# A change to a kernel

A Trainium2 kernel in raw Bass. Each change is traced through the code before it is run; then its result is given, and at the end why.

## The inputs

From the reference program:

~~~python
kernel_name = 'mk_seq_postln_d1_jaxref_r4_f42767'
_drawn_inputs = setup_inputs
def setup_inputs(seed: int=0):
    np.random.seed(seed)
    _w = jnp.asarray
    def _L0_attn_setup():
        import jax, jax.numpy as jnp
        import numpy as np
        from jax import lax
        H = 16
        MB = 16
        LR = 1.0
        ROPE_BASE = 10000.0
        LN_EPS = 1e-05
        def _rotate_half(u):
            u1, u2 = jnp.split(u, 2, axis=-1)
            return jnp.concatenate([-u2, u1], axis=-1)
        key = jax.random.key(seed)
        ks = jax.random.split(key, 4)
        B, S, D = (4, 1024, 512)
        x = jax.random.normal(ks[0], (B, S, D), dtype=jnp.float32)
        scale = 1.0 / np.sqrt(D)
        Wk = jax.random.normal(ks[1], (D, D), dtype=jnp.float32) * scale
        Wv = jax.random.normal(ks[2], (D, D), dtype=jnp.float32) * scale
        Wo = jax.random.normal(ks[3], (D, D), dtype=jnp.float32) * scale
        ln_gamma = jnp.ones((D,), dtype=jnp.float32)
        ln_beta = jnp.zeros((D,), dtype=jnp.float32)
        return {'x': x, 'Wk': Wk, 'Wv': Wv, 'Wo': Wo, 'ln_gamma': ln_gamma, 'ln_beta': ln_beta}
    _L0_attn_in = _L0_attn_setup()
    def _L0_ffn_setup():
        import jax, jax.numpy as jnp
        import numpy as np
        HIDDEN = 512
        INTER = 1408
        B, S = (2, 512)
        def _ternary(key, shape):
            return jax.random.randint(key, shape, -1, 2).astype(jnp.float32)
        key = jax.random.key(seed)
        ks = jax.random.split(key, 7)
        x = jax.random.normal(ks[0], (B, S, HIDDEN), dtype=jnp.float32)
        gate_w = _ternary(ks[1], (INTER, HIDDEN))
        up_w = _ternary(ks[2], (INTER, HIDDEN))
        down_w = _ternary(ks[3], (HIDDEN, INTER))
        gate_s = jax.random.uniform(ks[4], (INTER,), minval=0.01, maxval=0.1, dtype=jnp.float32)
        up_s = jax.random.uniform(ks[5], (INTER,), minval=0.01, maxval=0.1, dtype=jnp.float32)
        down_s = jax.random.uniform(ks[6], (HIDDEN,), minval=0.01, maxval=0.1, dtype=jnp.float32)
        return {'x': x, 'gate_w': gate_w, 'up_w': up_w, 'down_w': down_w, 'gate_s': gate_s, 'up_s': up_s, 'down_s': down_s}
    _L0_ffn_in = _L0_ffn_setup()
    _d = {'L0_attn_x': _L0_attn_in['x'], 'L0_attn_Wk': _L0_attn_in['Wk'], 'L0_attn_Wv': _L0_attn_in['Wv'], 'L0_attn_Wo': _L0_attn_in['Wo'], 'L0_attn_ln_gamma': _L0_attn_in['ln_gamma'], 'L0_attn_ln_beta': _L0_attn_in['ln_beta'], 'L0_ffn_gate_w': _L0_ffn_in['gate_w'], 'L0_ffn_up_w': _L0_ffn_in['up_w'], 'L0_ffn_down_w': _L0_ffn_in['down_w'], 'L0_ffn_gate_s': _L0_ffn_in['gate_s'], 'L0_ffn_up_s': _L0_ffn_in['up_s'], 'L0_ffn_down_s': _L0_ffn_in['down_s']}
    _x0 = _d['L0_attn_x']
    _d['L0_attn_x'] = jax.random.normal(jax.random.fold_in(jax.random.key(seed), 1), (2, 4096, 512), dtype=_x0.dtype)
    del _x0
    return _d
def setup_inputs(seed=0):
    import zlib
    import numpy as np
    out = dict(_drawn_inputs(seed))
    spreads = {'L0_attn_ln_gamma': (1.0, 0.2), 'L0_attn_ln_beta': (0.0, 0.1)}
    factors = {}
    for name, (base, spread) in spreads.items():
        noise = np.random.default_rng([zlib.crc32(name.encode()), seed]).standard_normal(out[name].shape)
        drawn = base * np.exp(spread * noise) if base else spread * noise
        out[name] = jnp.asarray(drawn.astype(out[name].dtype))
    for name, factor in factors.items():
        out[name] = (out[name] * factor).astype(out[name].dtype)
    return out
~~~

## The kernel

This version passes the check below. Parts that the changes do not touch are left out, as marked.

~~~python
from contextlib import ExitStack
import numpy as np
import concourse.bass as bass
from concourse import mybir
F32 = mybir.dt.float32
F32R = mybir.dt.float32r
I32 = mybir.dt.int32
U16 = mybir.dt.uint16
ACT = mybir.ActivationFunctionType
ALU = mybir.AluOpType
AX = mybir.AxisListType
P = 128
BATCH, SEQ, DM = 2, 4096, 512
HEAD = 32
MB = 16
NC = DM // P
NG = BATCH * NC
HQ = P // HEAD
NT = SEQ // P
NS = P // MB
INTER = 1408
NM = INTER // P
TOK = BATCH * P
RING = 3
SLOTS = 2 * NS
FFN_SLOT = 14
EARLY_GU, LATE_GU = {14: 0, 15: 1}, {0: 2, 2: 3, 3: 4, 5: 5, 7: 6, 8: 7, 9: 8, 10: 9, 11: 10}
EARLY_DOWN, LATE_DOWN = {15: 0}, {0: 1, 2: 2, 3: 3, 5: 4, 8: 5, 9: 6, 10: 7, 11: 8, 12: 9, 13: 10}
EARLY_HIGH, LATE_HIGH = {15: 0}, {0: 1, 1: 2, 3: 3, 4: 4, 6: 5, 8: 6, 9: 7, 10: 8, 11: 9, 12: 10}
EARLY_LOW, LATE_LOW = {15: 0}, {0: 1, 1: 2, 3: 3, 4: 4, 6: 5, 8: 6, 9: 7, 10: 8, 11: 9, 12: 10}
WEIGHED = {(1, 9): (0,), (1, 11): (1,), (1, 13): (2,), (1, 15): (3,), (2, 1): (4, 5), (2, 3): (6, 7), (2, 5): (8,),
           (2, 9): (9, 10), (2, 10): (11,)}
PARTS = 4
EARLY_TICKS = 3
HALF_UNITS = {1: (0, 2), 2: (2, NC)}
LN_EPS = 1e-5
STEP = 2.0 / (MB * HEAD)
assert STEP == 2.0 ** -8 and NG * MB == P
def within(n):
    return 0 <= n < NT
def build(nc, xT, x, wkT, wvT, woT, gamma, beta, gwT, uwT, dwT, gs, us, ds_row, rope, ident, ident_rep, out):
    with ExitStack() as ctx:
        def sb(name, shape, dt=F32):
            return ctx.enter_context(nc.sbuf_tensor(name, shape, dt))
        def sem(name):
            return ctx.enter_context(nc.semaphore(name))
        k_scr = nc.dram_tensor("k_scr", [BATCH, P, DM], F32, kind="Internal").ap()
        v_scr = nc.dram_tensor("v_scr", [BATCH, P, DM], F32, kind="Internal").ap()
        z_scr = nc.dram_tensor("z_scr", [NS, P, 2, P], F32, kind="Internal").ap()
        kT_scr = nc.dram_tensor("kT_scr", [HQ, HEAD, HQ, NG, HEAD], F32, kind="Internal").ap()
        zT_scr = nc.dram_tensor("zT_scr", [HQ, HEAD, HQ, NG, HEAD], F32, kind="Internal").ap()
        x1T_scr = nc.dram_tensor("x1T_scr", [HQ, HEAD, HQ, NG, HEAD], F32, kind="Internal").ap()
        gw_scr = nc.dram_tensor("gw_scr", [PARTS, DM, INTER // PARTS], F32, kind="Internal").ap()
        uw_scr = nc.dram_tensor("uw_scr", [PARTS, DM, INTER // PARTS], F32, kind="Internal").ap()
        dw_scr = nc.dram_tensor("dw_scr", [INTER, DM], F32, kind="Internal").ap()
# ... lines 56 to 62 left out
        PIECES = [(w, c, c + 1) for w in (gw, uw) for c in range(NC)] + [(dw, c, min(c + 3, NM)) for c in range(0, NM, 3)]
# ... lines 64 to 69 left out
        ln_beta = sb("ln_beta", [P, NC])
        eye = sb("eye", [P, P])
# ... lines 72 to 76 left out
        k_sin = sb("k_sin", [P, DM])
        v_tok = [sb("v_tok", [P, DM]), k_sin]
        k_rows = sb("k_rows", [P, NS, P])
        v_rows = sb("v_rows", [P, NS, 2, P])
        kT = sb("kT", [P, HQ, NG, HEAD])
        k_cols = sb("k_cols", [P, HQ, NG, 2, 2 * MB])
        err = sb("err", [P, NG // 2, HQ, HEAD])
        state = sb("state", [P, NG, 2 * HEAD])
        eye_rep = k_rows[:, 0:2, :].rearrange("p i (g e) -> p (i g) e", e=HEAD)
        z_tok = sb("z_tok", [P, BATCH, DM])
        x_tok = sb("x_tok", [P, BATCH, DM])
        x1_tok = [sb(f"x1_tok{i}", [P, BATCH, DM]) for i in range(2)]
        turned = sb("turned", [P, HQ, NG, HEAD])
        landed = sb("landed", [P, HQ, NG, HEAD])
        x1_hi = sb("x1_hi", [P, NC, BATCH, P], F32R)
# ... lines 92 to 97 left out
        moments = sb("moments", [P, 3, BATCH, 2])
        var_eps = sb("var_eps", [P, 3, BATCH])
        spare = sb("spare", [P, 1])
        rstd = sb("rstd", [P, 3, BATCH])
        def bank(name):
            return ctx.enter_context(nc.psum_tensor(name, [P, 512], F32))
        def bank_pair(name):
            return ctx.enter_context(nc.psum_tensor(name, [P, 2, 512], F32))
        state_acc = bank_pair("state_acc")
        z_acc = bank_pair("z_acc")
        gu_acc = bank("gu_acc")
        down_acc = [bank("down_acc0"), bank("down_acc1")]
        work = bank("work")
        wk_in = sem("wk_in")
        wv_in = sem("wv_in")
        wo_in = sem("wo_in")
# ... lines 114 to 122 left out
        small_in = sem("small_in")
        zeroed = sem("zeroed")
# ... lines 125 to 134 left out
        v_stored = sem("v_stored")
        rows_in = [sem("rows_in0"), sem("rows_in1")]
        k_turned = sem("k_turned")
        kT_stored = sem("kT_stored")
        kT_in = sem("kT_in")
        k_cols_ready = sem("k_cols_ready")
        state_begun = sem("state_begun")
        z_done = sem("z_done")
        z_saved = sem("z_saved")
        err_ready = sem("err_ready")
        state_added = sem("state_added")
        state_ready = sem("state_ready")
        z_stored = sem("z_stored")
# ... lines 148 to 179 left out
        def run(tick):
            for t in range(-1, NT + 4):
                tick(t)
        def k_bank(n, b):
            return down_acc[0] if n == 0 and b == 1 else work
        def v_bank(n, b):
            return (gu_acc, down_acc[1])[b] if n == 0 else work
# ... lines 187 to 193 left out
        def _(sp):
            def load_x_fm(n):
                if n >= 1:
                    sp.wait_ge(x_low, 2 * n)
                for b in range(BATCH):
                    sp.dma_start(x_fm[:, :, b, :],
                                 xT[:, b, rows(n)].rearrange("(c p) t -> p c t", p=P)).then_inc(x_fm_in, 16)
                if n >= 2:
                    sp.wait_ge(k_mul, 6 * (n - 1))
                sp.dma_start(rot[n % 2][:], rope[rows(n), :].rearrange("t (a d) -> t a d", a=2)
                             ).then_inc(rot_in[n % 2], 16)
            def store_z(n, i0, i1):
                if i0 == 0 and n >= 1:
                    sp.wait_ge(zn_turned, 2 * n)
                sp.wait_ge(z_saved, NS * n + i1)
                sp.dma_start(z_scr[i0:i1].rearrange("i p q c -> p i q c"), v_rows[:, i0:i1]).then_inc(z_stored, 16)
            def load_z(n, i0, i1, stored):
                sp.wait_ge(z_stored, 48 * n + stored)
# ... lines 212 to 216 left out
            def load_rows(scr, half, b):
                i0 = half * NS // 2
                for hg in range(NC):
                    g = b * NC + hg
                    r = slice(g * MB, (g + 1) * MB)
                    place = k_rows[r] if scr is k_scr else v_rows[r, :, g % 2, :]
                    sp.dma_start(place[:, i0:i0 + NS // 2, :],
                                 scr[b, i0 * MB:i0 * MB + P // 2, hg * P:(hg + 1) * P]
                                 .rearrange("(i t) c -> t i c", t=MB)).then_inc(rows_in[half], 16)
            def load_k_half0(n):
                sp.wait_ge(k_stored, 16 * (n + 1))
                if n == 0:
                    sp.wait_ge(state_begun, 2 * HQ)
                else:
                    sp.wait_ge(state_added, 4 * NS * (n - 1) + 2 * NS)
                for b in range(BATCH):
                    load_rows(k_scr, 0, b)
            def load_v_half0(n, b):
                sp.wait_ge(v_stored, 32 * n + 32)
                if n >= 1:
                    sp.wait_ge(state_added, 4 * NS * (n - 1) + 2 * NS)
                    sp.wait_ge(z_stored, 48 * (n - 1) + 16)
                load_rows(v_scr, 0, b)
            def load_k_half1(n):
                if n >= 1:
                    sp.wait_ge(state_added, 4 * NS * n)
                for b in range(BATCH):
                    load_rows(k_scr, 1, b)
# ... lines 245 to 302 left out
            for c in range(NC):
                sp.dma_start(x1_tok[c // 2][:, c % 2, :], wkT[c * P:(c + 1) * P, :]).then_inc(wk_in, 16)
            load_x_fm(0)
            for c in range(NC):
                sp.dma_start((x_tok, z_tok)[c // 2][:, c % 2, :], wvT[c * P:(c + 1) * P, :]).then_inc(wv_in, 16)
            for dst, src in ((gate_scale, gs), (up_scale, us), (down_scale, ds_row), (ln_gamma, gamma),
                             (ln_beta, beta), (eye, ident)):
                sp.dma_start(dst[:], src).then_inc(small_in, 16)
            sp.dma_start(eye_rep, ident_rep.rearrange("p (g e) -> p g e", g=NG)).then_inc(small_in, 16)
            sp.wait_ge(w_low, NC)
            for c in range(NC):
                sp.dma_start(x1_tok[c // 2][:, c % 2, :], woT[c * P:(c + 1) * P, :]).then_inc(wo_in, 16)
            sp.wait_ge(zeroed, 5)
            def tick(t):
                sc, o, y = t - 1, t - 2, t - 4
                if within(sc):
                    load_k_half1(sc)
                if within(y):
                    sp.wait_ge(y_ready, 2 * y + 2)
                    sp.dma_start(out[:, rows(y), :].rearrange("b t f -> t b f"), y_tok[:]).then_inc(out_stored, 16)
                if within(sc):
                    load_v_half1(sc)
                if within(o):
                    load_x(o)
                if within(t):
                    store_v(t, 0)
                if within(o):
                    store_znT(o)
                if within(t):
                    store_k(t)
                if within(o):
                    load_znT(o)
                if within(t):
                    store_v(t, 1)
                if within(sc):
                    store_z(sc, 0, NS // 2)
                if within(t) and t >= 1:
                    store_kT(t)
                if within(sc):
                    load_z(sc, 0, NS // 2, 16)
                if within(t) and t >= 1:
                    load_kT(t)
                if within(t):
                    load_k_half0(t)
                if within(o):
                    store_x1T(o)
                if within(t):
                    load_v_half0(t, 0)
                if within(o):
                    load_x1T(o)
                if within(t):
                    load_v_half0(t, 1)
                if within(t + 2):
                    load_x_fm(t + 2)
                if within(sc):
                    store_z(sc, NS // 2, NS - 1)
                    load_z(sc, NS // 2, NS - 1, 32)
                    store_z(sc, NS - 1, NS)
                    load_z(sc, NS - 1, NS, 48)
            run(tick)
            sp.wait_ge(out_stored, 16 * NT)
        @block.gpsimd
        def _(pool):
            for buf in (v_rows, k_cols, err, state):
                pool.memset(buf[:], 0.0).then_inc(zeroed, 1)
            pool.memset(neg_half[:], -0.5).then_inc(zeroed, 1)
            pool.wait_ge(zeroed, 5)
            def inverse_root(norm, n):
                pool.wait_ge(var_done[norm], n + 1)
                pool.tensor_tensor(rstd[:, norm, :], var_eps[:, norm, :], neg_half[:], ALU.pow
                                   ).then_inc(rstd_done[norm], 1)
            def add_rotated(n, b):
                pool.wait_ge(k_mul, 6 * n + 3 * b + 3)
                pool.tensor_tensor(k_tok[:, b, :], k_tok[:, b, :], k_sin[:], ALU.add).then_inc(k_ready, 1)
            def copy_k_cols(n, half):
                if half == 0:
                    pool.wait_ge(kT_in, 16 * (n + 1))
                if n >= 1:
                    pool.wait_ge(z_done, 4 * NS * (n - 1) + 2 * NS * (half + 1))
                a = slice(half * HQ // 2, (half + 1) * HQ // 2)
                for p in range(2):
                    dst = k_cols[:, a, :, :, p * MB:(p + 1) * MB].rearrange("p a (q o) i t -> p o (a q) i t", o=2)[:, p]
                    src = kT[:, a].rearrange("p a (q o) (i t) -> p o (a q) i t", o=2, t=MB)[:, p]
                    pool.tensor_copy(dst, src).then_inc(k_cols_ready, 1)
            def low_hid(n, m):
                pool.wait_ge(hid_hi_ready, NM * n + m + 1)
                pool.tensor_tensor(hid_lo[m % RING][:], hid[m % 2][:], hid_hi[m % RING][:].bitcast(F32),
                                   ALU.subtract).then_inc(hid_lo_ready, 1)
            def add_residual(n, b):
                pool.wait_ge(y_scaled, 2 * n + b + 1)
                pool.tensor_tensor(y_tok[:, b, :], y_tok[:, b, :], x1_tok[n % 2][:, b, :], ALU.add
                                   ).then_inc(y_added, 1)
            def add_bias(n, b):
                if b == 0:
                    if n == 0:
                        pool.wait_ge(bias_ready, 1)
                    pool.wait_ge(x_tok_in, 16 * (n + 1))
                pool.tensor_tensor(x_tok[:, b, :], x_tok[:, b, :], o_bias[:], ALU.add).then_inc(x_biased, 1)
            def tick(t):
                sc, o, f1, f2, y = t - 1, t - 2, t - 2, t - 3, t - 3
                for s in range(SLOTS):
                    if within(sc) and s == 2:
                        copy_k_cols(sc, 1)
                    if within(t) and s == 10:
                        copy_k_cols(t, 0)
                    if within(o) and s == 9:
                        inverse_root(1, o)
                    if within(f2) and s in LATE_LOW:
                        low_hid(f2, LATE_LOW[s])
                    if within(f1) and s in EARLY_LOW:
                        low_hid(f1, EARLY_LOW[s])
                    if within(o) and s == 1:
                        inverse_root(0, o)
                    if within(t) and s == 3:
                        add_rotated(t, 1)
                    if within(o) and s == 4:
                        add_bias(o, 0)
                        add_bias(o, 1)
                    if within(t + 1) and s == 13:
                        add_rotated(t + 1, 0)
                    if within(y) and s == 14:
                        add_residual(y, 0)
                        add_residual(y, 1)
                    if within(y) and s == 15:
                        inverse_root(2, y)
                    if t == 2 and s == 11:
                        pool.wait_ge(low_half_max, len(PIECES) + 1)
                        pool.partition_all_reduce(low_most[:], low_half[:, len(PIECES):], P,
                                                  bass.bass_isa.ReduceOp.max).then_inc(low_half_known, 1)
            run(tick)
        @block.scalar
        def _(act):
            def copy_state():
                for h in range(HQ):
                    q = slice(h * HEAD, (h + 1) * HEAD)
                    e = slice(h % 2 * HEAD, (h % 2 + 1) * HEAD)
                    act.activation(state[q, :, e].rearrange("p (r g) e -> p r g e", r=2),
                                   state_acc[q, :, 0:P].rearrange("p r (g e) -> p r g e", e=HEAD),
                                   ACT.Copy, scale=-STEP).then_inc(state_ready, 1)
            def high_part(w, stage, c):
                act.activation(w[0][:, c, :], stage[c // 2][:, c % 2, :], ACT.Copy).then_inc(w_high, 1)
            def save_z(n, i):
                act.wait_ge(err_ready, 4 * NS * n + 4 * i + 4)
                act.activation(v_rows[:, i].rearrange("p a (r c) -> p a r c", r=2),
                               z_acc[:, :, 0:P].rearrange("p r (a c) -> p a r c", a=2), ACT.Copy
                               ).then_inc(z_saved, 1)
            def keep_state(n, i):
                act.wait_ge(state_added, 4 * NS * n + 4 * i + 4)
                copy_state()
            def gate(n, m):
                act.wait_ge(gu_done, NM * n + m + 1)
                if m >= 2:
                    act.wait_ge(hid_lo_ready, NM * n + m - 1)
                elif n >= 1:
                    act.wait_ge(hid_lo_ready, NM * n)
                act.activation(hid[m % 2][:], gu_acc[:, 0:TOK], ACT.Silu, scale=gate_scale[:, m:m + 1]
                               ).then_inc(silu_done, 1)
            def high_hid(n, m):
                act.wait_ge(hid_ready, NM * n + m + 1)
                if m >= RING:
                    act.wait_ge(down_done, NM * n + m - RING + 1)
                elif n >= 1:
                    act.wait_ge(down_done, NM * n + min(m - 1, 0))
                act.activation(hid_hi[m % RING][:], hid[m % 2][:], ACT.Copy).then_inc(hid_hi_ready, 1)
            def copy_v(n, b):
                act.wait_ge(v_projected, 2 * n + b + 1)
                if b == 0 and n >= 1:
                    act.wait_ge(v_stored, 32 * n)
                if b == 1:
                    act.wait_ge(k_ready, 2 * n + 2)
                act.activation(v_tok[b][:], v_bank(n, b)[:], ACT.Copy).then_inc(v_ready, 1)
            def high_zn(n, b):
                if b == 0:
                    act.wait_ge(znT_in, 16 * (n + 1))
                if within(n + 2):
                    act.wait_ge(v_projected, 2 * (n + 2) + b + 1)
                else:
                    act.wait_ge(o_done, 2 * (n - 1) + b + 1)
                act.activation(token_blocks(fm[0], b), by_token(landed, b), ACT.Copy).then_inc(zn_high, 1)
# ... lines 482 to 494 left out
            def copy_ffn(i):
                if i < 2:
                    act.dma_start((gw_scr, uw_scr)[i], (gwT, uwT)[i].rearrange("r (k n) -> k r n", k=PARTS)
                                  ).then_inc(ffn_copied[i], 16)
                else:
                    act.dma_start(dw_scr.rearrange("(c p) n -> p c n", p=P), dwT.rearrange("(c p) n -> p c n", p=P)
                                  ).then_inc(ffn_copied[i], 16)
            def load_ffn(i, c0=0, c1=NC):
                act.wait_ge(ffn_copied[i], 16)
                if i < 2:
                    for c in range(c0, c1):
                        act.dma_start((gw, uw)[i][:, c, :].bitcast(F32).rearrange("p (k n) -> p k n", k=PARTS),
                                      (gw_scr, uw_scr)[i][:, rows(c)].rearrange("k p n -> p k n")
                                      ).then_inc(ffn_in[i], 16)
                else:
                    act.dma_start(dw[:].bitcast(F32), dw_scr.rearrange("(c p) n -> p c n", p=P)).then_inc(ffn_in[i], 16)
            def turn_first_k():
                act.wait_ge(k_turned, 2)
                for a in range(HQ):
                    act.dma_start(kT_scr[:, :, a].rearrange("h d g t -> d h (g t)"),
                                  turned[a * HEAD:(a + 1) * HEAD].rearrange("d h g t -> d h (g t)")).then_inc(kT_stored, 16)
                act.wait_ge(kT_stored, 64)
                act.dma_start(kT[:].rearrange("p a g t -> p (a g t)"),
                              kT_scr.rearrange("h d a g t -> (h d) (a g t)")).then_inc(kT_in, 16)
# ... lines 519 to 521 left out
            def tick(t):
                sc, o, f1, f2 = t - 1, t - 2, t - 2, t - 3
                for s in range(SLOTS):
                    if within(t) and s == 5:
                        copy_v(t, 1)
                    if within(sc) and s == 14:
                        save_z(sc, s // 2)
                    if within(f2) and s in LATE_HIGH:
                        high_hid(f2, LATE_HIGH[s])
                    if within(f1) and s in EARLY_HIGH:
                        high_hid(f1, EARLY_HIGH[s])
                    if within(sc) and s % 2 == 1:
                        keep_state(sc, s // 2)
                    if within(o) and s == 5:
                        high_zn(o, 0)
                    if within(t + 1) and s == 15:
                        copy_v(t + 1, 0)
                    if within(f2) and s in LATE_GU:
                        gate(f2, LATE_GU[s])
# ... lines 541 to 551 left out
                    if t == -1 and s == 10:
                        act.wait_ge(wv_in, 16 * NC)
                        for c in range(NC):
                            high_part(wv, (x_tok, z_tok), c)
                        copy_ffn(0)
                    if t == 0 and s == 9:
                        act.wait_ge(zeroed, 5)
                        act.wait_ge(state_begun, 2 * HQ)
                        copy_state()
                        turn_first_k()
                        copy_ffn(1)
                        copy_ffn(2)
                        for c in range(NC):
                            act.wait_ge(wo_scaled, c + 1)
                            high_part(wo, x1_tok, c)
                        act.wait_ge(small_in, 16 * 7)
                    if t == 1 and s in (1, 3):
                        load_ffn(0, s - 1, s + 1)
                    if t == 1 and s in (9, 11):
                        load_ffn(1, s - 9, s - 7)
                    if t == 1 and s == 13:
                        load_ffn(2)
            run(tick)
        @block.tensor
        def _(pe):
            def begin_state():
                pe.wait_ge(small_in, 16 * 7)
                pe.wait_ge(zeroed, 5)
                for r in range(2):
                    for h in range(HQ):
                        q = slice(h * HEAD, (h + 1) * HEAD)
                        pe.matmul(state_acc[q, r, 0:P], lhsT=eye[:, q],
                                  rhs=eye_rep[:, r * NG // 2:(r + 1) * NG // 2, :], start=True, stop=False,
                                  skip_group_check=True, tile_position=(0, h * HEAD)).then_inc(state_begun, 1)
            def find_bias():
                pe.wait_ge(wo_in, 16 * NC)
                pe.wait_ge(k_mul, 6)
                for c in range(NC):
                    mm = pe.matmul(down_acc[0][:], lhsT=ln_beta[:, c:c + 1].to_broadcast([P, P]),
                                   rhs=x1_tok[c // 2][:, c % 2, :], start=(c == 0), stop=(c == NC - 1))
                mm.then_inc(bias_done, 1)
            def scan_z(n, i):
                if i % (NS // 2) == 0:
                    pe.wait_ge(k_cols_ready, 4 * n + (2 if i == 0 else 4))
                pe.wait_ge(state_ready, 4 * NS * n + 4 * i + 4)
                if i >= 1 or n >= 1:
                    pe.wait_ge(z_saved, NS * n + i)
                for odd in range(2):
                    for r in range(2):
                        k = slice(r * P // 2, (r + 1) * P // 2)
                        for j in range(NG // 2):
                            g = 2 * j + odd
                            mm = pe.matmul(z_acc[j * HEAD:(j + 1) * HEAD, r, odd * 2 * HEAD:(odd + 1) * 2 * HEAD],
                                           lhsT=k_cols[k, i // 2, g, i % 2, :], rhs=state[k, g, :], start=True, stop=True,
                                           skip_group_check=True, tile_position=(r * P // 2, j * HEAD))
                            if odd and r:
                                mm.then_inc(z_done, 1)
            def scan_state(n, i):
                if i % (NS // 2) == 0:
                    pe.wait_ge(rows_in[i // (NS // 2)], 256 * (n + 1))
                pe.wait_ge(err_ready, 4 * NS * n + 4 * i + 4)
                for r in range(2):
                    k = slice(r * P // 2, (r + 1) * P // 2)
                    for h in range(HQ):
                        q = slice(h * HEAD, (h + 1) * HEAD)
                        mm = pe.matmul(state_acc[q, r, 0:P], lhsT=k_rows[k, i, q], rhs=err[k, :, h, :],
                                       start=False, stop=False, skip_group_check=True,
                                       tile_position=(r * P // 2, h * HEAD))
                        if r:
                            mm.then_inc(state_added, 1)
            def project(b, w, done, c0=0, c1=NC, split=None, acc=work):
                for c in range(c0, c1):
                    if split is not None:
                        pe.wait_ge(w_low, split + c + 1)
                    for k, (p_x, p_w) in enumerate(((0, 0), (0, 1), (1, 0))):
                        mm = pe.matmul(acc[:], lhsT=fm[p_x][:, c, b, :], rhs=w[p_w][:, c, :],
                                       start=(c == 0 and k == 0), stop=(c == NC - 1 and k == 2))
                if c1 == NC:
                    mm.then_inc(done, 1)
            def gate_up(n, m, dt):
                if m == 0:
                    pe.wait_ge(x1_lo_ready, 2 * n + 2)
                if m >= 1 or n >= 1:
                    pe.wait_ge(hid_ready, NM * n + m)
                for k, w in enumerate((gw, uw)):
                    for c in range(NC):
                        for part in (x1_hi, x1_lo):
                            mm = pe.matmul(gu_acc[:, k * TOK:(k + 1) * TOK],
                                           lhsT=w[:, c, m * P:(m + 1) * P].bitcast(dt), rhs=part[:, c].bitcast(dt),
                                           start=(c == 0 and part is x1_hi), stop=(c == NC - 1 and part is x1_lo))
                mm.then_inc(gu_done, 1)
            def down(n, m, dt):
                pe.wait_ge(hid_lo_ready, NM * n + m + 1)
# ... lines 645 to 652 left out
            def project_k(n, b, c0, c1):
                if c0 == 0:
                    pe.wait_ge(x_low, 2 * n + b + 1)
                    if n >= 1 and b == 1:
                        pe.wait_ge(v_ready, 2 * n + 1)
                    elif n >= 3:
                        pe.wait_ge(o_added, 2 * (n - 2))
                    elif n >= 1:
                        pe.wait_ge(v_ready, 2 * n)
                project(b, wk, k_projected, c0, c1, split=0 if n == 0 and b == 0 else None, acc=k_bank(n, b))
# ... lines 663 to 679 left out
            def tick(t, ffn_dt=None, first=0, last=SLOTS):
                sc, o, f1, f2 = t - 1, t - 2, t - 2, t - 3
                for s in range(first, last):
                    if within(sc):
                        if s % 2 == 0:
                            scan_z(sc, s // 2)
                        else:
                            scan_state(sc, s // 2)
                    if within(f2) and s in LATE_GU:
                        gate_up(f2, LATE_GU[s], ffn_dt)
                    if within(f1) and s in EARLY_GU:
                        gate_up(f1, EARLY_GU[s], ffn_dt)
                    if t == 0 and s == 0:
                        begin_state()
                    if within(t) and t >= EARLY_TICKS and s == 1:
                        project_k(t, 1, 0, NC)
                    if within(t) and t >= EARLY_TICKS and s == 4:
                        project_v(t, 1, 0, NC)
                    if within(t) and t < EARLY_TICKS and s in (1, 2):
                        project_k(t, 1, *HALF_UNITS[s])
                    if within(t) and t < EARLY_TICKS and s in (4, 5):
                        project_v(t, 1, *HALF_UNITS[s - 3])
                    if t == 0 and s == 5:
                        find_bias()
                    if within(o) and s in (6, 7):
                        project_o(o, s - 6)
                    if within(t + 1) and t >= EARLY_TICKS and s == 12:
                        project_k(t + 1, 0, 0, NC)
                    if within(t + 1) and t < EARLY_TICKS and s in (11, 12):
                        project_k(t + 1, 0, *HALF_UNITS[s - 10])
                    if within(f2) and s in LATE_DOWN:
                        down(f2, LATE_DOWN[s], ffn_dt)
                    if within(f1) and s in EARLY_DOWN:
                        down(f1, EARLY_DOWN[s], ffn_dt)
                    if within(t + 1) and s in (13, 14):
                        c = 3 if t >= EARLY_TICKS else 2
                        project_v(t + 1, 0, *((0, c), (c, NC))[s - 13])
# ... lines 717 to 731 left out
        def _(dve):
# ... lines 733 to 769 left out
            def low_part(w, stage, c, first):
                dve.wait_ge(w_high, first + c + 1)
                dve.tensor_tensor(w[1][:, c, :], stage[c // 2][:, c % 2, :], w[0][:, c, :].bitcast(F32),
                                  ALU.subtract).then_inc(w_low, 1)
            def rotate(n, b):
                dve.wait_ge(k_projected, 2 * n + b + 1)
# ... lines 776 to 787 left out
                dve.tensor_tensor(k_tok[:, b, :].rearrange("p (h d) -> p h d", d=HEAD),
                                  acc[:].rearrange("p (h d) -> p h d", d=HEAD),
                                  rot[n % 2][:, 0:1, :].to_broadcast([P, heads, HEAD]), ALU.mult).then_inc(k_mul, 1)
                for a in range(2):
                    table = rot[n % 2][:, 1:2, a * HEAD // 2:(a + 1) * HEAD // 2]
                    dve.tensor_tensor(k_si[:, :, a, :], k_in[:, :, 1 - a, :],
                                      table.to_broadcast([P, heads, HEAD // 2]), ALU.mult).then_inc(k_mul, 1)
            def scan_err(n, i):
                if i % (NS // 2) == 0:
                    dve.wait_ge(rows_in[i // (NS // 2)], 256 * (n + 1))
                for j in range(NG // 2):
                    q = slice(j * HEAD, (j + 1) * HEAD)
                    g = j % 2 * 2
                    dve.wait_ge(z_done, 4 * NS * n + 4 * i + j + 1)
                    dve.tensor_tensor(err[q, g:g + 2, :, :].rearrange("p a (r h) e -> p a r (h e)", r=2),
                                      z_acc[q, :, 0:P].rearrange("p r (a c) -> p a r c", a=2),
                                      v_rows[q, i].rearrange("p a (r c) -> p a r c", r=2),
                                      ALU.subtract).then_inc(err_ready, 1)
            def scale_hid(n, m):
                dve.wait_ge(silu_done, NM * n + m + 1)
                dve.scalar_tensor_tensor(hid[m % 2][:], gu_acc[:, TOK:2 * TOK], up_scale[:, m:m + 1], hid[m % 2][:],
                                         ALU.mult, ALU.mult).then_inc(hid_ready, 1)
            def scale_y(n):
                if within(n + 1):
# ... lines 812 to 815 left out
                for b in range(BATCH):
                    dve.tensor_tensor(y_tok[:, b, :], down_acc[b][:], down_scale[:], ALU.mult).then_inc(y_scaled, 1)
            def low_zn(n, b):
                dve.wait_ge(zn_high, 2 * n + b + 1)
                dve.tensor_tensor(token_blocks(fm[1], b), by_token(landed, b),
                                  token_blocks(fm[0], b).bitcast(F32), ALU.subtract).then_inc(zn_low, 1)
            def add_o(n, b):
                dve.wait_ge(x_biased, 2 * n + b + 1)
                dve.wait_ge(o_done, 2 * n + b + 1)
                dve.tensor_tensor(x_tok[:, b, :], work[:], x_tok[:, b, :], ALU.add).then_inc(o_added, 1)
            def low_x(n, b):
                dve.wait_ge(x_high, 2 * n + b + 1)
                dve.tensor_tensor(fm[1][:, :, b, :], x_fm[:, :, b, :], fm[0][:, :, b, :].bitcast(F32),
                                  ALU.subtract).then_inc(x_low, 1)
            def low_x1(n, b):
                dve.wait_ge(x1_hi_ready, 2 * n + b + 1)
                dve.tensor_tensor(token_blocks(x1_lo, b), by_token(landed, b),
                                  token_blocks(x1_hi, b).bitcast(F32), ALU.subtract).then_inc(x1_lo_ready, 1)
            def weigh(piece):
                w, c0, c1 = PIECES[piece]
                dve.wait_ge(ffn_in[piece // NC], 16 * NC if piece < 2 * NC else 16)
                dve.tensor_reduce(low_half[:, piece:piece + 1],
                                  w[:, c0:c1, :].rearrange("p c n -> p (c n)").bitcast(U16)[:, 0::2],
                                  AX.X, ALU.max).then_inc(low_half_max, 1)
            for c in range(NC):
                low_part(wk, x1_tok, c, 0)
            def tick(t):
                sc, o, f1, f2 = t - 1, t - 2, t - 2, t - 3
                yd, yn = t - 3, t - 4
                for s in range(SLOTS):
                    if within(o) and s in (7, 8):
                        add_o(o, s - 7)
                    if within(sc) and s % 2 == 0:
                        scan_err(sc, s // 2)
                    if within(o) and s in (7, 8):
                        dve.wait_ge(o_added, 2 * o + s - 6)
                        stats_of(1, s - 7, x_tok)
# ... lines 853 to 900 left out
                        low_zn(o, 1)
                    if within(t + 1) and s == 7:
                        low_x(t + 1, 0)
                    if t == -1 and s == 12:
                        for c in range(NC):
                            low_part(wv, (x_tok, z_tok), c, NC)
                        dve.wait_ge(zeroed, 5)
                    if t == 0 and s == 8:
                        dve.wait_ge(small_in, 16 * 7)
                        dve.wait_ge(bias_done, 1)
                        dve.tensor_copy(o_bias[:], down_acc[0][:]).then_inc(bias_ready, 1)
                        for c in range(NC):
                            w = x1_tok[c // 2][:, c % 2, :]
                            dve.tensor_scalar(w, w, ln_gamma[:, c:c + 1], None, ALU.mult).then_inc(wo_scaled, 1)
                        for c in range(NC):
                            low_part(wo, x1_tok, c, 2 * NC)
# ... lines 917 to 922 left out
            run(tick)
def rope_table():
    inv = np.float32(1.0) / np.power(np.float32(10000.0), np.arange(0, HEAD, 2, dtype=np.float32) / np.float32(HEAD))
    freqs = np.arange(SEQ, dtype=np.float32)[:, None] * inv.astype(np.float32)[None, :]
    cos, sin = np.cos(freqs), np.sin(freqs)
    return np.concatenate([cos, cos, -sin, sin], axis=1).astype(np.float32)
def kernel(L0_attn_x, L0_attn_Wk, L0_attn_Wv, L0_attn_Wo, L0_attn_ln_gamma, L0_attn_ln_beta, L0_ffn_gate_w,
           L0_ffn_up_w, L0_ffn_down_w, L0_ffn_gate_s, L0_ffn_up_s, L0_ffn_down_s):
    import concourse.bacc as bacc
    from concourse.bass_utils import run_bass_kernel_spmd
    x = np.asarray(L0_attn_x)
    eye = np.eye(P, dtype=np.float32)
    eye_rep = np.zeros((P, NG, HEAD), np.float32)
    for p in range(P):
        eye_rep[p, :, p % HEAD] = -1.0 / STEP
    arrays = {
        "xT": x.transpose(2, 0, 1), "x": x,
        "wkT": np.asarray(L0_attn_Wk).T, "wvT": np.asarray(L0_attn_Wv).T, "woT": np.asarray(L0_attn_Wo).T,
        "gamma": np.asarray(L0_attn_ln_gamma).reshape(NC, P).T, "beta": np.asarray(L0_attn_ln_beta).reshape(NC, P).T,
        "gwT": np.asarray(L0_ffn_gate_w).T, "uwT": np.asarray(L0_ffn_up_w).T, "dwT": np.asarray(L0_ffn_down_w).T,
        "gs": np.asarray(L0_ffn_gate_s).reshape(NM, P).T, "us": np.asarray(L0_ffn_up_s).reshape(NM, P).T,
        "ds_row": np.broadcast_to(np.asarray(L0_ffn_down_s), (P, DM)),
        "rope": rope_table(), "ident": eye, "ident_rep": eye_rep.reshape(P, NG * HEAD),
    }
    arrays = {k: np.ascontiguousarray(v) for k, v in arrays.items()}
    nc = bacc.Bacc("TRN2", target_bir_lowering=False, num_devices=1)
    aps = [nc.dram_tensor(k, v.shape, F32, kind="ExternalInput").ap() for k, v in arrays.items()]
    aps.append(nc.dram_tensor("out", [BATCH, SEQ, DM], F32, kind="ExternalOutput").ap())
    build(nc, *aps)
# ... lines 952 to 954 left out
~~~

## The check

Each version is built for the chip and then run in the instruction-level simulator with its race detector on. The run must end, and the outputs must be finite and agree with the reference within bounds. A version can fail by a data race, a semaphore race, a deadlock, NaN or inf, wrong values, a read of memory that it has not written, or a refusal by the build. The simulator fills memory that was never written with NaN and refuses most reads of bytes that still belong to an earlier tile. The race detector takes semaphore waits and drains, with what follows from them, as order. Queue order serves between TensorE's matmuls and transposes, except in the row-tile case below; on another engine it does not order a compute instruction's write after an earlier compute instruction's read, whatever the distance. It also counts as data races, when nothing orders them, two engines on one PSUM bank and 32-partition quadrant, reads included; two matmuls from different row tiles of one tiling mode into one bank and quadrant; and two Pool instructions in which different Q7 cores both read or both write the same 16 partitions, the cores being counted from each operand's start partition. A wait on an engine's compute instruction covers its earlier compute instructions. Most reads of SBUF or PSUM bytes last written under another tensor's name are refused, padding included.

## Change 1, to the kernel above

~~~diff
--- before.py
+++ after.py
@@ -33,12 +33,14 @@
 PARTS = 4
 EARLY_TICKS = 3
 HALF_UNITS = {1: (0, 2), 2: (2, NC)}
+ZEROED = 3
+SMALL = 8
 LN_EPS = 1e-5
 STEP = 2.0 / (MB * HEAD)
 assert STEP == 2.0 ** -8 and NG * MB == P
 def within(n):
     return 0 <= n < NT
-def build(nc, xT, x, wkT, wvT, woT, gamma, beta, gwT, uwT, dwT, gs, us, ds_row, rope, ident, ident_rep, out):
+def build(nc, xT, x, wkT, wvT, woT, gamma, beta, gwT, uwT, dwT, gs, us, ds_row, rope, ident, begin, halves, out):
     with ExitStack() as ctx:
         def sb(name, shape, dt=F32):
             return ctx.enter_context(nc.sbuf_tensor(name, shape, dt))
@@ -80,9 +82,9 @@
         v_rows = sb("v_rows", [P, NS, 2, P])
         kT = sb("kT", [P, HQ, NG, HEAD])
         k_cols = sb("k_cols", [P, HQ, NG, 2, 2 * MB])
-        err = sb("err", [P, NG // 2, HQ, HEAD])
+        err = sb("err", [P, 2, HQ, HEAD])
+        half_step = sb("half_step", [P, 2])
         state = sb("state", [P, NG, 2 * HEAD])
-        eye_rep = k_rows[:, 0:2, :].rearrange("p i (g e) -> p (i g) e", e=HEAD)
         z_tok = sb("z_tok", [P, BATCH, DM])
         x_tok = sb("x_tok", [P, BATCH, DM])
         x1_tok = [sb(f"x1_tok{i}", [P, BATCH, DM]) for i in range(2)]
@@ -101,10 +103,9 @@
         rstd = sb("rstd", [P, 3, BATCH])
         def bank(name):
             return ctx.enter_context(nc.psum_tensor(name, [P, 512], F32))
-        def bank_pair(name):
-            return ctx.enter_context(nc.psum_tensor(name, [P, 2, 512], F32))
-        state_acc = bank_pair("state_acc")
-        z_acc = bank_pair("z_acc")
+        scan_acc = ctx.enter_context(nc.psum_tensor("scan_acc", [P, NG // 2, 512], F32))
+        z_acc = scan_acc[:, 2:4, 0:P]
+        step_acc = scan_acc[:, :, P:P + 2 * HEAD]
         gu_acc = bank("gu_acc")
         down_acc = [bank("down_acc0"), bank("down_acc1")]
         work = bank("work")
@@ -138,7 +139,6 @@
         kT_stored = sem("kT_stored")
         kT_in = sem("kT_in")
         k_cols_ready = sem("k_cols_ready")
-        state_begun = sem("state_begun")
         z_done = sem("z_done")
         z_saved = sem("z_saved")
         err_ready = sem("err_ready")
@@ -225,9 +225,7 @@
                                  .rearrange("(i t) c -> t i c", t=MB)).then_inc(rows_in[half], 16)
             def load_k_half0(n):
                 sp.wait_ge(k_stored, 16 * (n + 1))
-                if n == 0:
-                    sp.wait_ge(state_begun, 2 * HQ)
-                else:
+                if n >= 1:
                     sp.wait_ge(state_added, 4 * NS * (n - 1) + 2 * NS)
                 for b in range(BATCH):
                     load_rows(k_scr, 0, b)
@@ -306,13 +304,13 @@
             for c in range(NC):
                 sp.dma_start((x_tok, z_tok)[c // 2][:, c % 2, :], wvT[c * P:(c + 1) * P, :]).then_inc(wv_in, 16)
             for dst, src in ((gate_scale, gs), (up_scale, us), (down_scale, ds_row), (ln_gamma, gamma),
-                             (ln_beta, beta), (eye, ident)):
+                             (ln_beta, beta), (half_step, halves), (eye, ident)):
                 sp.dma_start(dst[:], src).then_inc(small_in, 16)
-            sp.dma_start(eye_rep, ident_rep.rearrange("p (g e) -> p g e", g=NG)).then_inc(small_in, 16)
+            sp.dma_start(state[:], begin.rearrange("p (g e) -> p g e", g=NG)).then_inc(small_in, 16)
             sp.wait_ge(w_low, NC)
             for c in range(NC):
                 sp.dma_start(x1_tok[c // 2][:, c % 2, :], woT[c * P:(c + 1) * P, :]).then_inc(wo_in, 16)
-            sp.wait_ge(zeroed, 5)
+            sp.wait_ge(zeroed, ZEROED)
             def tick(t):
                 sc, o, y = t - 1, t - 2, t - 4
                 if within(sc):
@@ -363,10 +361,10 @@
             sp.wait_ge(out_stored, 16 * NT)
         @block.gpsimd
         def _(pool):
-            for buf in (v_rows, k_cols, err, state):
+            for buf in (v_rows, k_cols):
                 pool.memset(buf[:], 0.0).then_inc(zeroed, 1)
             pool.memset(neg_half[:], -0.5).then_inc(zeroed, 1)
-            pool.wait_ge(zeroed, 5)
+            pool.wait_ge(zeroed, ZEROED)
             def inverse_root(norm, n):
                 pool.wait_ge(var_done[norm], n + 1)
                 pool.tensor_tensor(rstd[:, norm, :], var_eps[:, norm, :], neg_half[:], ALU.pow
@@ -432,23 +430,13 @@
             run(tick)
         @block.scalar
         def _(act):
-            def copy_state():
-                for h in range(HQ):
-                    q = slice(h * HEAD, (h + 1) * HEAD)
-                    e = slice(h % 2 * HEAD, (h % 2 + 1) * HEAD)
-                    act.activation(state[q, :, e].rearrange("p (r g) e -> p r g e", r=2),
-                                   state_acc[q, :, 0:P].rearrange("p r (g e) -> p r g e", e=HEAD),
-                                   ACT.Copy, scale=-STEP).then_inc(state_ready, 1)
             def high_part(w, stage, c):
                 act.activation(w[0][:, c, :], stage[c // 2][:, c % 2, :], ACT.Copy).then_inc(w_high, 1)
             def save_z(n, i):
-                act.wait_ge(err_ready, 4 * NS * n + 4 * i + 4)
+                act.wait_ge(err_ready, NS * n + i + 1)
                 act.activation(v_rows[:, i].rearrange("p a (r c) -> p a r c", r=2),
-                               z_acc[:, :, 0:P].rearrange("p r (a c) -> p a r c", a=2), ACT.Copy
+                               z_acc.rearrange("p r (a c) -> p a r c", a=2), ACT.Copy
                                ).then_inc(z_saved, 1)
-            def keep_state(n, i):
-                act.wait_ge(state_added, 4 * NS * n + 4 * i + 4)
-                copy_state()
             def gate(n, m):
                 act.wait_ge(gu_done, NM * n + m + 1)
                 if m >= 2:
@@ -530,8 +518,6 @@
                         high_hid(f2, LATE_HIGH[s])
                     if within(f1) and s in EARLY_HIGH:
                         high_hid(f1, EARLY_HIGH[s])
-                    if within(sc) and s % 2 == 1:
-                        keep_state(sc, s // 2)
                     if within(o) and s == 5:
                         high_zn(o, 0)
                     if within(t + 1) and s == 15:
@@ -555,16 +541,13 @@
                             high_part(wv, (x_tok, z_tok), c)
                         copy_ffn(0)
                     if t == 0 and s == 9:
-                        act.wait_ge(zeroed, 5)
-                        act.wait_ge(state_begun, 2 * HQ)
-                        copy_state()
                         turn_first_k()
                         copy_ffn(1)
                         copy_ffn(2)
                         for c in range(NC):
                             act.wait_ge(wo_scaled, c + 1)
                             high_part(wo, x1_tok, c)
-                        act.wait_ge(small_in, 16 * 7)
+                        act.wait_ge(small_in, 16 * SMALL)
                     if t == 1 and s in (1, 3):
                         load_ffn(0, s - 1, s + 1)
                     if t == 1 and s in (9, 11):
@@ -574,15 +557,6 @@
             run(tick)
         @block.tensor
         def _(pe):
-            def begin_state():
-                pe.wait_ge(small_in, 16 * 7)
-                pe.wait_ge(zeroed, 5)
-                for r in range(2):
-                    for h in range(HQ):
-                        q = slice(h * HEAD, (h + 1) * HEAD)
-                        pe.matmul(state_acc[q, r, 0:P], lhsT=eye[:, q],
-                                  rhs=eye_rep[:, r * NG // 2:(r + 1) * NG // 2, :], start=True, stop=False,
-                                  skip_group_check=True, tile_position=(0, h * HEAD)).then_inc(state_begun, 1)
             def find_bias():
                 pe.wait_ge(wo_in, 16 * NC)
                 pe.wait_ge(k_mul, 6)
@@ -593,9 +567,10 @@
             def scan_z(n, i):
                 if i % (NS // 2) == 0:
                     pe.wait_ge(k_cols_ready, 4 * n + (2 if i == 0 else 4))
-                pe.wait_ge(state_ready, 4 * NS * n + 4 * i + 4)
                 if i >= 1 or n >= 1:
-                    pe.wait_ge(z_saved, NS * n + i)
+                    pe.wait_ge(state_ready, 2 * (NS * n + i))
+                else:
+                    pe.wait_ge(small_in, 16 * SMALL)
                 for odd in range(2):
                     for r in range(2):
                         k = slice(r * P // 2, (r + 1) * P // 2)
@@ -609,15 +584,16 @@
             def scan_state(n, i):
                 if i % (NS // 2) == 0:
                     pe.wait_ge(rows_in[i // (NS // 2)], 256 * (n + 1))
-                pe.wait_ge(err_ready, 4 * NS * n + 4 * i + 4)
-                for r in range(2):
-                    k = slice(r * P // 2, (r + 1) * P // 2)
+                pe.wait_ge(err_ready, NS * n + i + 1)
+                for j in range(NG // 2):
+                    k = slice(j * HEAD, (j + 1) * HEAD)
+                    if j == 2:
+                        pe.wait_ge(z_saved, NS * n + i + 1)
                     for h in range(HQ):
                         q = slice(h * HEAD, (h + 1) * HEAD)
-                        mm = pe.matmul(state_acc[q, r, 0:P], lhsT=k_rows[k, i, q], rhs=err[k, :, h, :],
-                                       start=False, stop=False, skip_group_check=True,
-                                       tile_position=(r * P // 2, h * HEAD))
-                        if r:
+                        mm = pe.matmul(step_acc[q, j, :], lhsT=k_rows[k, i, q], rhs=err[k, :, h, :], start=True,
+                                       stop=True, skip_group_check=True, tile_position=(j * HEAD, h * HEAD))
+                        if j == NG // 2 - 1:
                             mm.then_inc(state_added, 1)
             def project(b, w, done, c0=0, c1=NC, split=None, acc=work):
                 for c in range(c0, c1):
@@ -689,8 +665,6 @@
                         gate_up(f2, LATE_GU[s], ffn_dt)
                     if within(f1) and s in EARLY_GU:
                         gate_up(f1, EARLY_GU[s], ffn_dt)
-                    if t == 0 and s == 0:
-                        begin_state()
                     if within(t) and t >= EARLY_TICKS and s == 1:
                         project_k(t, 1, 0, NC)
                     if within(t) and t >= EARLY_TICKS and s == 4:
@@ -795,14 +769,17 @@
             def scan_err(n, i):
                 if i % (NS // 2) == 0:
                     dve.wait_ge(rows_in[i // (NS // 2)], 256 * (n + 1))
-                for j in range(NG // 2):
-                    q = slice(j * HEAD, (j + 1) * HEAD)
-                    g = j % 2 * 2
-                    dve.wait_ge(z_done, 4 * NS * n + 4 * i + j + 1)
-                    dve.tensor_tensor(err[q, g:g + 2, :, :].rearrange("p a (r h) e -> p a r (h e)", r=2),
-                                      z_acc[q, :, 0:P].rearrange("p r (a c) -> p a r c", a=2),
-                                      v_rows[q, i].rearrange("p a (r c) -> p a r c", r=2),
-                                      ALU.subtract).then_inc(err_ready, 1)
+                dve.wait_ge(z_done, 4 * NS * n + 4 * i + 4)
+                dve.tensor_tensor(err[:].rearrange("p a (r h) e -> p a r (h e)", r=2),
+                                  z_acc.rearrange("p r (a c) -> p a r c", a=2),
+                                  v_rows[:, i].rearrange("p a (r c) -> p a r c", r=2),
+                                  ALU.subtract).then_inc(err_ready, 1)
+            def step_state(n, i):
+                dve.wait_ge(state_added, 4 * NS * n + 4 * i + 4)
+                for e in range(2):
+                    part = state[:, :, e * HEAD:(e + 1) * HEAD].rearrange("p (j o) e -> p j o e", o=2)
+                    dve.scalar_tensor_tensor(part, step_acc.rearrange("p j (o e) -> p j o e", o=2),
+                                             half_step[:, e:e + 1], part, ALU.mult, ALU.add).then_inc(state_ready, 1)
             def scale_hid(n, m):
                 dve.wait_ge(silu_done, NM * n + m + 1)
                 dve.scalar_tensor_tensor(hid[m % 2][:], gu_acc[:, TOK:2 * TOK], up_scale[:, m:m + 1], hid[m % 2][:],
@@ -843,6 +820,8 @@
                 sc, o, f1, f2 = t - 1, t - 2, t - 2, t - 3
                 yd, yn = t - 3, t - 4
                 for s in range(SLOTS):
+                    if within(sc) and s % 2 == 1:
+                        step_state(sc, s // 2)
                     if within(o) and s in (7, 8):
                         add_o(o, s - 7)
                     if within(sc) and s % 2 == 0:
@@ -904,9 +883,9 @@
                     if t == -1 and s == 12:
                         for c in range(NC):
                             low_part(wv, (x_tok, z_tok), c, NC)
-                        dve.wait_ge(zeroed, 5)
+                        dve.wait_ge(zeroed, ZEROED)
                     if t == 0 and s == 8:
-                        dve.wait_ge(small_in, 16 * 7)
+                        dve.wait_ge(small_in, 16 * SMALL)
                         dve.wait_ge(bias_done, 1)
                         dve.tensor_copy(o_bias[:], down_acc[0][:]).then_inc(bias_ready, 1)
                         for c in range(NC):
@@ -932,9 +911,11 @@
     from concourse.bass_utils import run_bass_kernel_spmd
     x = np.asarray(L0_attn_x)
     eye = np.eye(P, dtype=np.float32)
-    eye_rep = np.zeros((P, NG, HEAD), np.float32)
+    begin = np.zeros((P, NG, 2 * HEAD), np.float32)
+    halves = np.zeros((P, 2), np.float32)
     for p in range(P):
-        eye_rep[p, :, p % HEAD] = -1.0 / STEP
+        begin[p, :, p % (2 * HEAD)] = 1.0
+        halves[p, p // HEAD % 2] = -STEP
     arrays = {
         "xT": x.transpose(2, 0, 1), "x": x,
         "wkT": np.asarray(L0_attn_Wk).T, "wvT": np.asarray(L0_attn_Wv).T, "woT": np.asarray(L0_attn_Wo).T,
@@ -942,7 +923,8 @@
         "gwT": np.asarray(L0_ffn_gate_w).T, "uwT": np.asarray(L0_ffn_up_w).T, "dwT": np.asarray(L0_ffn_down_w).T,
         "gs": np.asarray(L0_ffn_gate_s).reshape(NM, P).T, "us": np.asarray(L0_ffn_up_s).reshape(NM, P).T,
         "ds_row": np.broadcast_to(np.asarray(L0_ffn_down_s), (P, DM)),
-        "rope": rope_table(), "ident": eye, "ident_rep": eye_rep.reshape(P, NG * HEAD),
+        "rope": rope_table(), "ident": eye, "begin": begin.reshape(P, NG * 2 * HEAD),
+        "halves": halves,
     }
     arrays = {k: np.ascontiguousarray(v) for k, v in arrays.items()}
     nc = bacc.Bacc("TRN2", target_bir_lowering=False, num_devices=1)
~~~

### Trace

1. Hunks in order.
 - Constants `ZEROED = 3`, `SMALL = 8`; `build` takes `begin, halves` for `ident_rep`.
 - `err` shrinks to `[P, 2, HQ, HEAD]`; `half_step [P, 2]` is new; the alias `eye_rep` over `k_rows` goes.
 - PSUM: `state_acc` and `z_acc` (two banks each) become one four-bank `scan_acc`; `z_acc` is banks 2-3, columns 0-127; `step_acc` is banks 0-3, columns 128-191.
 - Semaphore `state_begun` goes; `load_k_half0(0)` loses its wait.
 - SP: `half_step` and `state` loaded on `small_in`, eight DMAs.
 - Pool: memsets of `err` and `state` go.
 - ACT: `copy_state` and `keep_state` go; `save_z` counts `err_ready` by one per step.
 - PE: `begin_state` goes; `scan_z` and `scan_state` change waits, tiles and banks.
 - DVE: `scan_err` is one instruction; `step_state` is new, at the head of odd slots.
 - Host: `begin`, `halves`.

2. Counts. SP's tuple now has six entries plus `eye`, with `ln_beta` and `half_step` among them: gate_scale, up_scale, down_scale, ln_gamma, ln_beta, half_step, eye is seven, and `state` makes eight, so `16 * SMALL` = 128 is exact. Pool increments `zeroed` for `v_rows`, `k_cols` and `neg_half`: three, equal to `ZEROED`. PSUM: four banks replace two pairs, so eight are still used. SBUF: `err` falls from 2048 to 1024 bytes and `half_step` adds little.

3. Is the arithmetic the same? `begin[p, :, p % 64] = 1` places an identity in the block that `h % 2` selects, which equals the old `-STEP * (-1/STEP)`. `scan_state` with j=1: `k` is rows 32-63, that is g=2 and g=3; `rhs=err[k, :, h, :]` is 32 by 64, in order (odd, e). The block of the wrong parity is zero: `k_cols` keeps zero columns for it, and `v_rows` was zeroed and then receives z, which is zero there. So `step_acc[q, j, o*32+e]` is the sum for g=2j+o. `step_state` views `state` as `"p (j o) e -> p j o e"`, the same g. `halves[p, p//32 % 2] = -STEP` updates the own block; the other adds 0 times a finite sum to 0. The values match.

4. Does removing the `err` memset leave unwritten bytes? The single `tensor_tensor` writes all of `err[:]` (2 x 4 x 32) on 128 partitions before PE reads it. `state` gets all its bytes from the DMA, and `scan_z(0,0)` waits `small_in` 128. `step_acc` is written for j=0..3, h=0..3, all 64 columns, before `state_added` reaches 4. Closed.

5. PSUM ordering at step i. z goes to banks 2 (r=0) and 3 (r=1). DVE reads them after `z_done` 4i+4; the four increments sit on the last matmuls, and matmuls complete in program order. ACT reads them after `err_ready` i+1. PE at j=0,1 writes banks 0 and 1 only, while ACT may still read 2 and 3. At j=2 PE waits `z_saved` i+1 before touching bank 2. Then `step_state` reads all four banks after `state_added` 4i+4, and PE's next `scan_z` waits `state_ready` 2(i+1). For n=1, i=0 the wait is 16 = 2·8, after both updates of step 7. Row tile j has its own bank j, so no two row tiles of `scan_state` share one. The last step n=31, i=7 follows the same chain.

6. `err`, `state` and `k_rows` reuse. `scan_err(i+1)` waits for z(i+1), which follows `state_ready` of i, hence `state_added` of i: PE has finished with `err`. `step_state(i)` writes `state` after `scan_state(i)`, which follows `scan_z(i)`. Its read of the previous step's `state` is ordered through PE's waits. The lost `state_begun` wait in `load_k_half0(0)` guarded the `eye_rep` alias only, and nothing else printed uses `k_rows` earlier.

7. Operand legality. `scalar_tensor_tensor` has one tensor input from PSUM, the other from SBUF, and an SBUF `[P, 1]` scalar; the PSUM skill page limits VectorE to one PSUM tensor input. All start at partition 0. Tile positions (32j, 32h) match the operands' start partitions. The Trainium skill does not bound this instruction's free dims; the pattern needs three, or two once neighbouring dims merge.

8. Can the new waits close a cycle? PE slot 1 needs `z_saved` 1, ACT's work of slot 0. DVE slot 1 needs PE slot 1. In slot 5, t<3, ACT `copy_v(t, 1)` waits for PE's `project_v`, which follows `scan_state(2)`; that needs `save_z(2)`, whose place in ACT's tick is left out except for slot 14. `add_o` at slot 7 follows `step_state(3)`; `project_o(o, 1)` follows `scan_state(3)`, so no cycle there. The places of `low_x1` and `scale_hid` are left out. Nothing printed closes a cycle.

9. Removed blocks and the waits that leave with them. `copy_state` at t=0 took `zeroed` and `state_begun`; ACT's later `small_in` wait remains. `begin_state` ran on PE at t=0, s=0 and took `pe.wait_ge(small_in, 16 * 7)` and `pe.wait_ge(zeroed, 5)`. What on PE relied on these before t=1? `k_cols` is covered by `k_cols_ready`, which comes from Pool after its own `zeroed` wait. `find_bias`, at t=0, s=5, reads `lhsT=ln_beta[:, c:c + 1]`. `ln_beta` is one of the DMAs on `small_in`.

10. Does `find_bias` still have an order after that DMA? Its waits are `wo_in` 64 and `k_mul` 6. `wo_in` comes from four later DMAs on SP; between them SP waits only `w_low` NC, which DVE raises from `wk` data. SP prints no wait on `small_in`. The DMA skill page says a later DMA's full count tells nothing about an earlier one, even on the same queue. `k_mul` 6 comes from DVE's `rotate(0, 0)` and `rotate(0, 1)`, fed by `k_projected` and `rot`; DVE's printed wait `dve.wait_ge(small_in, 16 * SMALL)` stands at t=0, s=8, before `bias_done`, so it comes after the rotation that feeds `find_bias`.

11. Other possible chains: PE's earlier waits are `x_low` and `w_low`, over x and weights. ACT's printed `small_in` wait is at t=0, s=9. PE's own next `small_in` wait is in `scan_z(0, 0)`, at t=1. Parts of `rotate` and of PE's and DVE's preludes are left out; no printed line there touches `small_in`. So the DMA write of `ln_beta` and the matmul read of it stand unordered. In time the small DMA would normally land long before, so the values would probably be right.

12. Weighing. The scan's new bank sharing, the riskiest intended access, is closed by `pe.wait_ge(z_saved, NS * n + i + 1)`. Slots left out keep a small deadlock chance. The fault met first is `find_bias` reading `ln_beta` with no wait that follows from `small_in`: a missing order on every schedule, which a detector going by semaphore waits should report as a data race.

Verdict before the run: it fails with a data race (chance of passing: 17 in 100).

### Result

The version passed the check. It also gave the right result on a Trainium2 chip.

## Why change 1 passed

A near version failed with a data race:

~~~text
PsumBankConflict: PSUM bank conflict (core 0): PE WRITE(scan_acc) and the earlier Activation READ(scan_acc) both use PSUM bank 0, partitions 0-31, and nothing orders them: the earlier instruction is Activation instruction #28 and engine PE is only synchronized with Activation instructions through #26.
Prior Instruction I-5193 : ACT Activation wait:S[err_ready]>=1 out=[dt.float32@v_rows_set:[[2048, 128], [1, 256]]] in=[dt.float32@scan_acc_set:[[2048, 128], [64, 2], [512, 2], [1, 64]], 0, 1, 0] func=ActivationFunctionType.Copy  update:S[z_saved]++1
[cut]
~~~

From that version to this one:

~~~diff
--- before.py
+++ after.py
@@ -105,5 +105,5 @@
             return ctx.enter_context(nc.psum_tensor(name, [P, 512], F32))
         scan_acc = ctx.enter_context(nc.psum_tensor("scan_acc", [P, NG // 2, 512], F32))
-        z_acc = scan_acc[:, 0:2, 0:P]
+        z_acc = scan_acc[:, 2:4, 0:P]
         step_acc = scan_acc[:, :, P:P + 2 * HEAD]
         gu_acc = bank("gu_acc")
@@ -572,6 +572,4 @@
                 else:
                     pe.wait_ge(small_in, 16 * SMALL)
-                if i >= 1 or n >= 1:
-                    pe.wait_ge(z_saved, NS * n + i)
                 for odd in range(2):
                     for r in range(2):
@@ -590,4 +588,6 @@
                 for j in range(NG // 2):
                     k = slice(j * HEAD, (j + 1) * HEAD)
+                    if j == 2:
+                        pe.wait_ge(z_saved, NS * n + i + 1)
                     for h in range(HQ):
                         q = slice(h * HEAD, (h + 1) * HEAD)
~~~

The riskiest place is a bank that ACT still reads while PE writes the next product. `scan_err` raises `err_ready` to `NS * n + i + 1`, and both `save_z` and `scan_state` wait for that same value, so the two may start together.

Here z lies in banks 2 and 3 (`z_acc = scan_acc[:, 2:4, 0:P]`). `scan_state` writes bank j, so j = 0 and 1 touch only banks 0 and 1. Before j = 2 comes `pe.wait_ge(z_saved, NS * n + i + 1)`. The same wait, through `state_added`, also puts the bank reads of `step_state` after those of ACT. The next `scan_z` waits for `2 * (NS * n + i)` on `state_ready`, so both DVE updates are over.

The near version kept z in banks 0 and 1, and PE waited for `z_saved` only in `scan_z`, for the previous step. Its message shows ACT, on `err_ready` >= 1, reading from offset 0 with a 512 step, and a PE write to bank 0, partitions 0-31. The PE instruction is not named; it is likely `scan_state(0, 0)` at j = 0, h = 0.

The rule, one bank and quadrant for one engine at a time, is in the message and the PSUM skill page. The pass in the simulator is separate from the chip result, which was also right.

The trace in hindsight. Steps 10 to 12 went wrong; step 5 had the real risk right. Step 10 cited that a later DMA's full count "tells nothing about an earlier one, even on the same queue". The Trainium skill's DMA page says this of a later DMA on k = 1 engine after one on 16. It also says that each engine's semaphore increment lands only after every earlier write from that SDMA engine.

The sizes were not checked. `ln_beta` and each `woT` slice have 128 partitions on both sides, hence k = 16, on the SP queue, with `ln_beta` issued first. `pe.wait_ge(wo_in, 16 * NC)` needs all 64 increments, so on the chip by that page the bytes of `ln_beta` have landed. That the checker credits the same order is likely; its pass does not show by what path, and a left-out line may also order the pair.

Step 12's "missing order on every schedule" therefore fails. Step 8's open point about ACT's left-out slots did not become a deadlock.

To carry over. When a removed block takes a DMA wait with it, check whether a remaining wait on a later DMA of the same queue covers the earlier one, by counting the engines each uses. When accumulators come to share banks, check that each reader's completion is awaited before the first write to its bank.
